# A change to a kernel

A Trainium2 kernel in raw Bass. Each change is traced through the code before it is run; then its result is given, and at the end why.

## The inputs

The reference program's inputs, by name, type and shape:

~~~text
x: float32 [64, 128, 256]
ctx_1024: float32 [64, 128, 256]
g_xattn: float32 [2]
g_ffn: float32 [2]
L0_ffn_w1: float32 [1024, 256]
L0_ffn_conv_w: float32 [1024, 1, 3]
L0_ffn_conv_b: float32 [1024]
L0_ffn_w2: float32 [256, 1024]
L1_xattn_Wq: float32 [256, 256]
L1_xattn_Wk: float32 [256, 256]
L1_xattn_Wv: float32 [256, 256]
L1_ffn_gate_weight: float32 [8, 256]
L1_ffn_e_score_correction_bias: float32 [8]
L1_ffn_gate_proj: float32 [8, 128, 256]
L1_ffn_up_proj: float32 [8, 128, 256]
L1_ffn_down_proj: float32 [8, 256, 128]
~~~

## The kernel

This version passes the check below. Parts that the changes do not touch are left out, as marked.

~~~python
from contextlib import ExitStack
import concourse.bass as bass
from concourse import mybir
F32 = mybir.dt.float32
F16 = mybir.dt.float16
ALU = mybir.AluOpType
ACT = mybir.ActivationFunctionType
AX = mybir.AxisListType
P = 128
TILES = 64
D = 256
DC = D // P
# ... lines 13 to 18 stand in the diff
UNROLL = 8
HID = 1024
HC = HID // P
GT = 4
GROUPS = TILES // GT
GW = GT * P
EXPERTS = 8
EGROUPS = 4
TOP = 2
WS = 32.0
# ... lines 29 to 31 left out
def reach(engine, semaphore, value):
    if isinstance(value, int) and value <= 0:
        return
    engine.wait_ge(semaphore, value)
# ... lines 36 to 45 left out
def inside(t, count):
    return not isinstance(t, int) or 0 <= t < count
class Shared:
    pass
def load_stage(nc, io, m, sem):
# ... lines 51 to 59 left out
    with nc.Block() as block:
        @block.sync
        def _(sp):
            for c in range(chunks):
                sp.dma_start(m.x[:, c * per:(c + 1) * per, :], x_view[:, c * per:(c + 1) * per, :]).then_inc(x_in[c], 16)
            for c in range(chunks):
                sp.dma_start(m.ctx[:, c * per:(c + 1) * per, :], ctx_view[:, c * per:(c + 1) * per, :]).then_inc(ctx_in[c], 16)
            sp.wait_ge(ctx_in[0], 16)
        @block.scalar
        def _(act):
            act.dma_start(m.gates[:, 0:2], io["g_xattn"].rearrange("(a n) -> a n", a=1).broadcast_to([P, 2])).then_inc(gates_in, 16)
            act.dma_start(m.gates[:, 2:4], io["g_ffn"].rearrange("(a n) -> a n", a=1).broadcast_to([P, 2])).then_inc(gates_in, 16)
            act.wait_ge(gates_in, 32)
            nc.scalar.activation(m.tanh_gates[:, :], m.gates[:, :], ACT.Tanh).then_inc(tanh_made, 1)
            act.wait_ge(tanh_made, 1)
        @block.gpsimd
        def _(pool):
            nc.gpsimd.memset(m.ident32[:, :], 1.0).then_inc(const_made, 1)
            pool.wait_ge(const_made, 1)
            nc.gpsimd.affine_select(out=m.ident32[:, :], in_=m.ident32[:, :], pattern=[[-1, P]], compare_op=ALU.is_equal,
                                    fill=0.0, base=0, channel_multiplier=1).then_inc(const_made, 1)
            pool.wait_ge(const_made, 2)
            nc.gpsimd.tensor_copy(m.ident16[:, :], m.ident32[:, :]).then_inc(const_made, 1)
            nc.gpsimd.memset(m.ones32[:, :], 1.0).then_inc(const_made, 1)
            pool.wait_ge(const_made, 4)
        @block.vector
        def _(dve):
            for c in range(chunks):
                dve.wait_ge(x_in[c], 16)
                with dve.Fori(c * per // UNROLL, (c + 1) * per // UNROLL) as j:
                    for u in range(UNROLL):
                        nc.vector.bn_stats(m.stats[:, j * UNROLL + u, :], m.x[:, j * UNROLL + u, :])
def deviation_stage(nc, m, sem, name, start_loads=None):
# ... lines 93 to 96 left out
    with nc.Block() as block:
        if start_loads is not None:
            @block.sync
            def _(sp):
                start_loads(sp)
        @block.vector
        def _(dve):
            even_mean, even_dev, odd_mean, odd_dev = (m.stats[:, :, k] for k in (1, 2, 4, 5))
            nc.vector.tensor_tensor(m.mean2[:, :], even_mean, odd_mean, ALU.add).then_inc(joined, 1)
            nc.vector.tensor_tensor(m.root[:, :], even_mean, odd_mean, ALU.subtract).then_inc(joined, 1)
            nc.vector.tensor_tensor(m.rstd2[:, :], even_dev, odd_dev, ALU.add).then_inc(joined, 1)
            dve.wait_ge(joined, 3)
            nc.vector.tensor_scalar(m.mean2[:, :], m.mean2[:, :], 0.5, None, ALU.mult).then_inc(joined, 1)
            nc.vector.scalar_tensor_tensor(out=m.root[:, :], in0=m.root[:, :], scalar=D / 4.0, in1=m.root[:, :],
                                           op0=ALU.mult, op1=ALU.mult).then_inc(joined, 1)
            dve.wait_ge(joined, 5)
            nc.vector.tensor_tensor(m.rstd2[:, :], m.rstd2[:, :], m.root[:, :], ALU.add).then_inc(joined, 1)
            dve.wait_ge(joined, 6)
            nc.vector.tensor_scalar(m.rstd2[:, :], m.rstd2[:, :], 1.0 / D, LN_EPS, ALU.mult, ALU.add).then_inc(biased, 1)
            dve.wait_ge(rooted, 1)
            nc.vector.reciprocal(m.rstd2[:, :], m.root[:, :]).then_inc(inverted, 1)
            dve.wait_ge(inverted, 1)
        @block.scalar
        def _(act):
            act.wait_ge(biased, 1)
            nc.scalar.activation(m.root[:, :], m.rstd2[:, :], ACT.Sqrt).then_inc(rooted, 1)
def projection_weights(nc, io, m, w_hi, w_lo, psum, make_spread, sem):
    with ExitStack() as ctx:
# ... lines 125 to 128 left out
        def start_loads(sp):
            for n, name in enumerate(("L1_xattn_Wq", "L1_xattn_Wk", "L1_xattn_Wv")):
                sp.dma_start(raw[:, n, :, :], io[name].rearrange("(c p) d -> p c d", p=P)).then_inc(loaded, 16)
        deviation_stage(nc, m, sem, "deviation", start_loads)
        block = ctx.enter_context(nc.Block())
        @block.vector
        def _(dve):
            dve.wait_ge(loaded, 48)
            dve.wait_ge(hi_ok, 1)
            nc.vector.scalar_tensor_tensor(out=lo[:], in0=raw[:], scalar=WS, in1=hi[:], op0=ALU.mult, op1=ALU.subtract).then_inc(lo_ok, 1)
            for n in range(4):
                dve.wait_ge(turned, n + 1)
                dst = (w_hi, w_lo)[n // 2][:, n % 2, :]
                nc.vector.tensor_copy(dst, psum[n % 2][:, 0:6 * P]).then_inc(copied, 1)
            dve.wait_ge(copied, 4)
        @block.scalar
        def _(act):
            act.wait_ge(loaded, 48)
            nc.scalar.activation(hi[:], raw[:], ACT.Copy, scale=WS).then_inc(hi_ok, 1)
        @block.gpsimd
        def _(pool):
            make_spread(pool)
        @block.tensor
        def _(pe):
            for n in range(4):
                pe.wait_ge((hi_ok, lo_ok)[n // 2], 1)
                reach(pe, copied, n - 1)
                src = (hi, lo)[n // 2]
                for k in range(6):
# ... lines 158 to 172 stand in the diff
            return ctx.enter_context(nc.psum_tensor(f"a{layer}_{name}", [P, 2048 // (4 if dt == F32 else 2)], dt))
        turn = [bank("turn0", F16), bank("turn1", F16)]
        spread = sb("spread", [P, PAIRS, P], F16)
        spread_made = sem("spread_made")
        def make_spread(pool):
            nc.gpsimd.memset(spread[:], scale * scale).then_inc(spread_made, 1)
            pool.wait_ge(spread_made, 1)
            nc.gpsimd.affine_select(out=spread[:], in_=spread[:], pattern=[[-1, PAIRS], [0, P]],
                                    compare_op=ALU.is_equal, fill=0.0, base=0, channel_multiplier=1).then_inc(spread_made, 1)
            pool.wait_ge(spread_made, 2)
            nc.gpsimd.affine_select(out=spread[:], in_=spread[:], pattern=[[-1, PAIRS], [0, P]],
                                    compare_op=ALU.not_equal, fill=scale * scale, base=-SLOT, channel_multiplier=1).then_inc(spread_made, 1)
            pool.wait_ge(spread_made, 3)
        if layer:
            w_hi, w_lo = sb("w_hi", [P, DC, 3 * D], F16), sb("w_lo", [P, DC, 3 * D], F16)
            projection_weights(nc, io, m, w_hi, w_lo, turn, make_spread, sem)
        else:
            deviation_stage(nc, m, sem, "deviation")
        score = [bank(f"score{n}") for n in range(1 if layer else 2)]
# ... lines 192 to 241 stand in the diff
                    make_spread(pool)
        with nc.Block() as block:
            if layer:
                @block.sync
                def _(sp):
                    sp.wait_ge(cl_ok, 3 * EXPERTS)
# ... lines 248 to 253 stand in the diff
                    reach(pe, neg_ok, t + 1)
                    nc.tensor.transpose(score[-1][:, :].bitcast(F16)[:, 0:P], neg_max[:, u % 2, :, :].rearrange("p r n -> p (r n)"),
                                        m.ident16[:, :]).then_inc(m_turn, 1)
                def do_scores(t, u, g, after_turn):
                    if g == 0:
                        reach(pe, q_copied, t + 1)
                        reach(pe, k_copied, t + 1)
                    reach(pe, max_ok, t * NG + (g + 1 - len(score)))
                    if g == len(score) - 1 and after_turn:
# ... lines 263 to 269 left out
                def do_scores_t(t, u, g):
                    if g == 0:
                        reach(pe, m_copied, t + 1)
                    reach(pe, exp_ok, t * NG + (g - 1))
                    for k in range(HG):
                        h, half = head_of(g, k)
                        r = SLOT * half
                        dst = score_t[g % 2][:, k * P:(k + 1) * P]
                        nc.tensor.matmul(dst, k_turned[r:r + SLOT, u % 4, h // 2, :], q_turned[r:r + SLOT, u % 4, h // 2, :],
                                         start=True, stop=False)
# ... lines 280 to 302 stand in the diff
                                                   m.ident16[:, :])
                    last.then_inc(signal, 1)
                def turn_q(i, t, u):
                    reach(pe, ql_ok, t + 1)
                    if layer and inside(i - 1, TILES):
                        reach(pe, s_copied, i)
                    else:
                        reach(pe, q_copied, t)
                    turn_stack(turn[0], q_stack[:, u % 2, :, :, :], q_turn)
                def turn_k(t, u):
                    reach(pe, kl_ok, t + 1)
                    reach(pe, k_copied, t)
                    turn_stack(turn[1], k_stack[:, u % KR, :, :, :], k_turn)
                if layer:
                    parts = ((0, w_hi), (0, w_lo), (2, w_hi))
                    def project(dst, first, cols, u, source, signal):
                        for n, (part, w) in enumerate(parts):
                            for c in range(DC):
# ... lines 321 to 329 stand in the diff
                    uT, uS, uE, uV = ((u - lag) % UNROLL for lag in (TL, SL, EL, VL))
                    if run_exps:
                        turn_maxima(i - EL, uE)
                    if run_project:
                        reach(pe, s_copied, i)
# ... lines 335 to 348 stand in the diff
                            reach(pe, cl_ok, i + 1)
                            if run_turn:
                                reach(pe, q_copied, i - (TL - 1))
                            else:
                                reach(pe, s_copied, i)
                            for n in range(4 * DC):
                                last = nc.tensor.transpose(turn[0][:, n * P:(n + 1) * P],
                                                           split[:, u % 2, n // DC, (n % DC) * P:(n % DC + 1) * P], m.ident16[:, :])
                            last.then_inc(s_turn, 1)
                        if run_values and g == 3:
                            for values_g in range(NG):
                                do_values(i - VL, uV, values_g)
                        if run_exps:
                            do_scores_t(i - EL, uE, g)
                        if g == (1 if layer else 2) and run_turn:
                            turn_k(i - TL, uT)
                run_steps(pe, step, UNROLL, head, TILES, last_lag)
            @block.vector
            def _(dve):
                def take_max(t, g):
                    reach(dve, scores_ok, t * NG + (g + 1))
                    nc.vector.tensor_reduce(maxes[:, g * HG:(g + 1) * HG],
# ... lines 371 to 399 stand in the diff
                    if layer and inside(i - 2, TILES):
# ... lines 401 to 428 stand in the diff
                        take_max(i - SL, 3)
                        reach(dve, max_ok, (i - SL) * NG + NG)
                        nc.vector.tensor_scalar(neg_max[:, uS % 2, :, 0:PAIRS].rearrange("p r (a k) -> p r a k", k=HG),
                                                maxes[:, :].rearrange("p (a r k) -> p r a k", r=2, k=HG), -1.0 / (scale * scale), None,
                                                ALU.mult).then_inc(neg_ok, 1)
# ... lines 434 to 447 stand in the diff
                nc.scalar.preload_act_table(ACT.Exp)
                def do_exp(t, u, g):
# ... lines 450 to 459 stand in the diff
                    if not layer and isinstance(i, int) and i == head - 1:
                        for loaded in m.ctx_in[1:]:
                            act.wait_ge(loaded, 16)
                    if inside(i, TILES):
                        if layer:
# ... lines 465 to 472 stand in the diff
                        nc.scalar.activation(q_stack[:, (u - 1) % 2, :, 0:2, :], twice(q_ps[:, 0:D]), ACT.Relu).then_inc(qh_ok, 1)
                    if run_exps:
                        do_exp(i - EL, uE, 0)
# ... lines 476 to 485 stand in the diff
                        reach(act, k_turn, i - (TL - 1))
                        nc.scalar.activation(k_turned[:, (u - TL) % 4, :, :], turn[1][:, :].rearrange("p (n k) -> p n k", k=P), ACT.Copy).then_inc(k_copied, 1)
                    if run_exps:
# ... lines 489 to 504 stand in the diff
                            nc.gpsimd.tensor_tensor(split[:, u % 2, 3, :], m.ctx[:, i, :], split[:, u % 2, 1, :],
# ... lines 506 to 519 stand in the diff
    with ExitStack() as ctx:
        def sem(name):
            return ctx.enter_context(nc.semaphore(f"b_{name}"))
        def sb(name, shape, dt=F32):
            return ctx.enter_context(nc.sbuf_tensor(f"b_{name}", shape, dt))
        def bank(name, dt=F32):
            return ctx.enter_context(nc.psum_tensor(f"b_{name}", [P, 2048 // (4 if dt == F32 else 2)], dt))
        turn = [bank("turn0", F16), bank("turn1", F16)]
        hid = [bank("hid0"), bank("hid1")]
        out = [bank("out0"), bank("out1")]
# ... lines 530 to 537 left out
        with ExitStack() as prep:
# ... lines 539 to 545 left out
            def start_loads(sp):
                sp.dma_start(raw[0][:].rearrange("p (c d) -> p c d", c=HC), io["L0_ffn_w1"].rearrange("(c p) d -> p c d", p=P)).then_inc(w1_in, 16)
                sp.dma_start(raw[1][:].rearrange("p (c d) -> p c d", c=DC), io["L0_ffn_w2"].rearrange("(c p) d -> p c d", p=P)).then_inc(w_in, 16)
                with nc.allow_non_contiguous_dma(reason="small"):
                    sp.dma_start(taps[:], io["L0_ffn_conv_w"].rearrange("(c p) a k -> p c (a k)", p=P)).then_inc(taps_in, 16)
                    sp.dma_start(conv_b[:], io["L0_ffn_conv_b"].rearrange("(c p) -> p c", p=P)).then_inc(taps_in, 16)
# ... lines 552 to 554 left out
            def _(pe):
                pe.wait_ge(rows_ok, 2)
                nc.tensor.matmul(peaks[:, 0:2], m.ones32[:, :], rows[:, :], start=True, stop=True).then_inc(total_ok, 1)
                pe.wait_ge(chain, 13)
                for n in range(4):
                    reach(pe, copied, n - 1)
                    for k in range(8):
                        q = (n % 2) * 8 + k
                        a, b = (q % HC, q // HC) if n < 2 else (q % DC, q // DC)
                        width = D if n < 2 else HID
                        last = nc.tensor.transpose(turn[n % 2][:, k * P:(k + 1) * P],
                                                   tern[n // 2][:, a * width + b * P:a * width + (b + 1) * P], m.ident16[:, :])
                    last.then_inc(turned, 1)
            @block.vector
            def _(dve):
# ... lines 570 to 575 left out
                nc.vector.tensor_reduce(rows[:, 0:1], raw[0][:], AX.X, ALU.add, apply_absolute_value=True).then_inc(rows_ok, 1)
                dve.wait_ge(w_in, 16)
                nc.vector.tensor_reduce(rows[:, 1:2], raw[1][:], AX.X, ALU.add, apply_absolute_value=True).then_inc(rows_ok, 1)
# ... lines 579 to 591 left out
                for n in range(4):
                    dve.wait_ge(turned, n + 1)
                    dst = w1t[:, n % 2, :] if n < 2 else w2t[:, 4 * (n % 2):4 * (n % 2) + 4, :].rearrange("p c d -> p (c d)")
                    nc.vector.tensor_copy(dst, turn[n % 2][:, :]).then_inc(copied, 1)
                dve.wait_ge(copied, 4)
        normed = sb("normed", [P, GT, D])
# ... lines 598 to 611 left out
        (norm_ok, in_ok, deq_ok, hi_ok, lo_ok, t_turn, t_copied, hid_ok, tap_r, tap_l, conv_ok, hidden_ok,
         peak_ok, peak_turn, mid_ok, diag_ok, spread_ok, mult_ok, ints_ok, out_ok, fin_ok) = (sem(n) for n in (
             "norm_ok", "in_ok", "deq_ok", "hi_ok", "lo_ok", "t_turn", "t_copied", "hid_ok", "tap_r", "tap_l", "conv_ok",
             "hidden_ok", "peak_ok", "peak_turn", "mid_ok", "diag_ok", "spread_ok", "mult_ok", "ints_ok", "out_ok", "fin_ok"))
        with nc.Block() as block:
            @block.tensor
            def _(pe):
# ... lines 619 to 628 left out
                def second_product(t, half):
# ... lines 630 to 637 left out
                    if half == 1:
                        last.then_inc(out_ok, 1)
# ... lines 640 to 668 left out
            def _(dve):
                def convolve(t, u, c):
                    reach(dve, tap_l, t * HC + (c + 1))
                    dst = hidden[:, u % 2, c, :].rearrange("p (t k) -> p t k", k=P)[:, :, 0:P - 1]
                    nc.vector.scalar_tensor_tensor(out=dst, in0=hid[c % 2][:, :].rearrange("p (t k) -> p t k", k=P)[:, :, 1:P],
                                                   scalar=taps[:, c, 2:3], in1=dst, op0=ALU.mult, op1=ALU.add).then_inc(tap_r, 1)
                def largest(t, u, half):
                    last = half == 1
                    reach(dve, hidden_ok, t * HC + (HC if last else HC // 2))
                    dst = peak_half if last else peak_t
                    src = hidden[:, u % 2, half * HC // 2:(half + 1) * HC // 2, :].rearrange("p c k -> p k c")
                    nc.vector.tensor_reduce(dst[:, :], src, AX.X, ALU.max, apply_absolute_value=True).then_inc(peak_ok, 1)
# ... lines 681 to 683 left out
                def rescale(t, u, c):
                    if c == POOL_CHUNKS:
                        reach(dve, scales_ok, t + 1)
                    nc.vector.tensor_tensor(hidden[:, u % 2, c, :], hidden[:, u % 2, c, :], scales[:, :], ALU.mult).then_inc(mult_ok, 1)
                def round_hidden(t, u, n):
# ... lines 689 to 695 left out
                    nc.vector.tensor_scalar(ints[:, c, :], hidden[:, u % 2, c, :], MAGIC, MAGIC, ALU.add, ALU.subtract).then_inc(ints_ok, 1)
                def token_scales(t, u):
# ... lines 698 to 702 left out
                    nc.vector.reciprocal(scale_mid[:], peak_mid[:]).then_inc(mid_ok, 1)
# ... lines 704 to 738 left out
                def step(j, u):
                    for c in range(HC + 2):
                        if c < HC and inside(j - 1, GROUPS):
                            convolve(j - 1, u - 1, c)
                        if c == 1 and inside(j - 3, GROUPS):
                            t = j - 3
                            reach(dve, out_ok, t + 1)
                            for k in range(GT):
                                x = m.x[:, t * GT + k, :]
                                last = nc.vector.scalar_tensor_tensor(out=x, in0=out[k // 2][:, (k % 2) * D:(k % 2 + 1) * D],
# ... lines 749 to 771 left out
            def _(act):
                nc.scalar.preload_act_table(ACT.Silu)
                def split(j):
# ... lines 775 to 805 left out
            def _(pool):
                def step(j, u):
                    for c in range(HC):
                        if inside(j - 1, GROUPS):
# ... lines 810 to 812 left out
                            dst = hidden[:, (u - 1) % 2, c, :].rearrange("p (t k) -> p t k", k=P)[:, :, 1:P]
# ... lines 814 to 833 left out
def expert_stage(nc, io, m):
    lag, head = 2, 2
    with ExitStack() as ctx:
        def sem(name):
            return ctx.enter_context(nc.semaphore(f"e_{name}"))
        def sb(name, shape, dt=F32):
            return ctx.enter_context(nc.sbuf_tensor(f"e_{name}", shape, dt))
        def bank(name, dt=F32):
            return ctx.enter_context(nc.psum_tensor(f"e_{name}", [P, 2048 // (4 if dt == F32 else 2)], dt))
# ... lines 843 to 845 left out
        wt = {name: sb(f"{name}_t", [P, 2, DC, EXPERTS * P], F16) for name in ("gate", "up")}
# ... lines 847 to 853 left out
        with ExitStack() as prep:
# ... lines 855 to 866 left out
            def _(pool):
# ... lines 868 to 882 left out
            def _(act):
                for n in range(4):
                    if n < 3:
                        act.wait_ge(loaded[n], 16 if n < 2 else 32)
                        nc.scalar.activation(hi[n][:], raw[n], ACT.Copy, scale=WS).then_inc(hi_made, 1)
                    for c in range(DC if n else 0):
                        act.wait_ge(hi_turned, 2 * (n - 1) + c + 1)
                        dst, blocks = turned_to(n - 1, 0, c)
                        nc.scalar.activation(dst, blocks(turn[c][:, :]), ACT.Copy).then_inc(hi_copied, 1)
                act.wait_ge(hi_copied, 6)
            @block.vector
            def _(dve):
                for n in range(4):
# ... lines 896 to 900 left out
                    for c in range(DC if n else 0):
                        dve.wait_ge(lo_turned, 2 * (n - 1) + c + 1)
                        dst, blocks = turned_to(n - 1, 1, c)
# ... lines 904 to 913 left out
            def _(pe):
                for n in range(3):
                    for part, (made, turned, copied, dst, src) in enumerate((
                            (hi_made, hi_turned, hi_copied, turn, hi), (lo_made, lo_turned, lo_copied, turn_lo, lo))):
                        pe.wait_ge(made, n + 1)
                        for c in range(DC):
                            reach(pe, copied, 2 * n + c - 1)
                            for e in range(EXPERTS):
                                last = nc.tensor.transpose(dst[c][:, e * P:(e + 1) * P], src[n][:, e, c * P:(c + 1) * P], m.ident16[:, :])
                            last.then_inc(turned, 1)
        normed = sb("normed", [P, GT, D])
# ... lines 925 to 945 left out
        with nc.Block() as block:
            @block.sync
            def _(sp):
                view = io["out"].rearrange("b s d -> s b d")
                def step(j, u):
                    if inside(j - 2, GROUPS):
                        t = j - 2
                        reach(sp, fin_ok, t + 1)
                        sp.dma_start(view[:, (t * GT):(t * GT) + GT, :] if isinstance(t, int) else view[:, bass.ds(t * GT, GT), :],
                                     m.x[:, (t * GT):(t * GT) + GT, :] if isinstance(t, int) else m.x[:, bass.ds(t * GT, GT), :]).then_inc(stored, 16)
                run_steps(sp, step, 2, head, GROUPS, lag)
                sp.wait_ge(stored, 16 * GROUPS)
            @block.tensor
            def _(pe):
# ... lines 960 to 967 left out
                def down(t, e):
# ... lines 969 to 972 left out
                    for k in range(GT):
                        dst = out[k // 2][:, (k % 2) * D:(k % 2 + 1) * D]
# ... lines 975 to 1031 left out
            def _(dve):
# ... lines 1033 to 1084 left out
                def step(j, u):
# ... lines 1086 to 1091 left out
                    for e in range(EXPERTS):
                        if inside(j - 1, GROUPS):
                            expert(j - 1, u - 1, e)
                        if e == 0 and inside(j - 2, GROUPS):
                            t = j - 2
                            reach(dve, down_ok, t * EXPERTS + EXPERTS)
                            for k in range(GT):
                                x = m.x[:, t * GT + k, :]
                                last = nc.vector.scalar_tensor_tensor(out=x, in0=out[k // 2][:, (k % 2) * D:(k % 2 + 1) * D],
# ... lines 1101 to 1114 left out
            def _(act):
# ... lines 1116 to 1137 left out
            def _(pool):
                def step(j, u):
                    if inside(j, GROUPS):
                        reach(pool, hi_ok, j + 1)
                        nc.gpsimd.tensor_tensor(n_parts[:, 1, :, :], normed[:], n_parts[:, 0, :, :], ALU.subtract).then_inc(lo_ok, 1)
                    for e in range(EXPERTS):
                        if inside(j - 1, GROUPS):
                            reach(pool, ahi_ok, (j - 1) * EXPERTS + (e + 1))
                            nc.gpsimd.tensor_tensor(a_parts[:, e % 2, 1, :], act3[:, e % 2, :], a_parts[:, e % 2, 0, :],
                                                    ALU.subtract).then_inc(alo_ok, 1)
                run_steps(pool, step, 2, head, GROUPS, lag)
def build_program(nc, io):
    with ExitStack() as ctx:
        m = Shared()
        def sb(name, shape, dt=F32):
            return ctx.enter_context(nc.sbuf_tensor(name, shape, dt))
        def sem(name):
            return ctx.enter_context(nc.semaphore(name))
        m.x = sb("x", [P, TILES, D])
        m.gates, m.tanh_gates = sb("gates", [P, 4]), sb("tanh_gates", [P, 4])
        m.ident32, m.ident16 = sb("ident32", [P, P]), sb("ident16", [P, P], F16)
        m.ones32 = sb("ones32", [P, P])
        m.stats = sb("stats", [P, TILES, 6])
        m.mean2 = sb("mean", [P, TILES])
        m.root = sb("root", [P, TILES])
        m.rstd2 = sb("rstd", [P, TILES])
        m.rstd, m.mean = m.rstd2[:, :], m.mean2[:, :]
        m.router_raw, m.router_bias = sb("router_raw", [P, DC, EXPERTS]), sb("router_bias", [P, EXPERTS])
        m.ctx = sb("ctx", [P, TILES, D])
# ... lines 1167 to 1170 left out
        m.rstd, m.mean = (v[:, :].rearrange("p (j k) -> p j k", k=GT) for v in (m.rstd2, m.mean2))
        bitnet_stage(nc, io, m)
        m.rstd, m.mean = m.rstd2[:, :], m.mean2[:, :]
        attention_stage(nc, io, m, 1, sem)
        deviation_stage(nc, m, sem, "dev3")
        m.rstd, m.mean = (v[:, :].rearrange("p (j k) -> p j k", k=GT) for v in (m.rstd2, m.mean2))
# ... lines 1177 to 1195 left out
~~~

## The check

Each version is built for the chip and then run in the instruction-level simulator with its race detector on. The run must end, and the outputs must be finite and agree with the reference within bounds. A version can fail by a data race, a semaphore race, a deadlock, NaN or inf, wrong values, a read of memory that it has not written, or a refusal by the build. The simulator fills memory that was never written with NaN and refuses most reads of bytes that still belong to an earlier tile.

## Change 1, to the kernel above

~~~diff
--- before.py
+++ after.py
@@ -13,6 +13,7 @@
 HEADS = 16
 DH = D // HEADS
 SLOT = 4 * DH
+VW = 2 * DH
 HG = 4
 NG = HEADS // HG
 PAIRS = HEADS // 2
@@ -158,15 +159,24 @@
                     last = nc.tensor.transpose(psum[n % 2][:, k * P:(k + 1) * P],
                                                src[:, k // 2, k % 2, (n % 2) * P:(n % 2 + 1) * P], m.ident16[:, :])
                 last.then_inc(turned, 1)
+def recycle(nc, held):
+    nc.clear_and_free_semaphores(held)
+    with nc.Block() as block:
+        @block.sync
+        def _(sp):
+            sp.nop()
 def attention_stage(nc, io, m, layer, sem_scope):
     L = layer
     scale = WS if layer else 1.0
     TL, SL, EL, VL = (n + L for n in (1, 2, 3, 4))
-    last_lag = 1 + VL
+    FL, last_lag = VL + 1, VL + 2
     head = UNROLL * (-(-last_lag // UNROLL))
     with ExitStack() as ctx:
+        held = []
+        ctx.callback(recycle, nc, held)
         def sem(name):
-            return ctx.enter_context(nc.semaphore(f"a{layer}_{name}"))
+            held.append(nc.alloc_semaphore(f"a{layer}_{name}"))
+            return held[-1]
         def sb(name, shape, dt):
             return ctx.enter_context(nc.sbuf_tensor(f"a{layer}_{name}", shape, dt))
         def bank(name, dt=F32):
@@ -192,50 +202,49 @@
         score_t = [bank("score_t0"), bank("score_t1")]
         out = bank("out")
         if layer:
-            q_ps, kv_ps = bank("q_ps"), bank("kv_ps")
+            q_ps, kv_ps, out_t = bank("q_ps"), bank("kv_ps"), out
         else:
-            unread = bank("unread")
-        KR, NR = (2, 1) if layer else (UNROLL, 2)
+            out_t = bank("out_t")
+        KR, VR = 2, (4 if layer else UNROLL)
         q_stack = sb("q_stack", [P, 2, HEADS, 4, DH], F16)
         k_stack = sb("k_stack", [P, KR, HEADS, 4, DH], F16)
         q_turned = sb("q_turned", [P, 4, HEADS // 2, P], F16)
         k_turned = sb("k_turned", [P, 4, HEADS // 2, P], F16)
-        normed = sb("normed", [P, NR, D], F32)
-        exp32 = sb("exp32", [P, NG, HG * P], F32)
-        exp_hi = sb("exp_hi", [P, 2, NG, HG, P], F16)
-        exp_lo = sb("exp_lo", [P, 2, NG, HG, P], F16)
+        normed = sb("normed", [P, 2, D], F32)
+        v_pad = sb("v_pad", [P, VR, HEADS, VW], F32)
+        exp32 = sb("exp32", [P, 2, NG, HG * P], F32)
+        out_t_sb = sb("out_t_sb", [P, NG, P], F32)
         maxes = sb("maxes", [P, HEADS], F32)
         neg_max = sb("neg_max", [P, 2, 2, SLOT], F16)
         neg_max_t = sb("neg_max_t", [P, 2, P], F16)
         rsum = sb("rsum", [P, HEADS], F32)
-        mixed = sb("mixed", [P, HEADS, DH], F32)
+        mixed = sb("mixed", [P, 2, D], F32)
         gate = sb("gate", [P, 1], F32)
         if layer:
             split = sb("split", [P, 2, 4, D], F16)
             split_t = sb("split_t", [P, 2, 4 * DC, P], F16)
-            v_hi = sb("v_hi", [P, UNROLL, HEADS, DH + 1], F16)
-            v_lo = sb("v_lo", [P, UNROLL, HEADS, DH], F16)
         made, nf_ok, qh_ok, ql_ok, kh_ok, kl_ok = (sem(n) for n in ("made", "nf_ok", "qh_ok", "ql_ok", "kh_ok", "kl_ok"))
         q_turn, k_turn, m_turn = sem("q_turn"), sem("k_turn"), sem("m_turn")
         q_copied, k_copied, m_copied = sem("q_copied"), sem("k_copied"), sem("m_copied")
         scores_ok, max_ok, neg_ok = sem("scores_ok"), sem("max_ok"), sem("neg_ok")
-        scores_t_ok, exp_ok, exp_lo_ok = sem("scores_t_ok"), sem("exp_ok"), sem("exp_lo_ok")
-        values_ok, out_read, fin_ok = sem("values_ok"), sem("out_read"), sem("fin_ok")
+        scores_t_ok, exp_ok, v_ok = sem("scores_t_ok"), sem("exp_ok"), sem("v_ok")
+        values_ok, evicted, out_ok, rsum_ok, out_read, fin_ok = (sem(n) for n in (
+            "values_ok", "evicted", "out_ok", "rsum_ok", "out_read", "fin_ok"))
         if layer:
             nh_ok, nl_ok, ch_ok, cl_ok = sem("nh_ok"), sem("nl_ok"), sem("ch_ok"), sem("cl_ok")
-            s_turn, s_copied, q_proj, kv_proj, vl_ok = sem("s_turn"), sem("s_copied"), sem("q_proj"), sem("kv_proj"), sem("vl_ok")
+            s_turn, s_copied, q_proj, kv_proj = sem("s_turn"), sem("s_copied"), sem("q_proj"), sem("kv_proj")
         with nc.Block() as block:
             @block.vector
             def _(dve):
                 nc.vector.memset(q_stack[:, :, :, 3, :], 0.0).then_inc(made, 1)
                 nc.vector.memset(neg_max[:], 0.0).then_inc(made, 1)
                 nc.vector.memset(k_stack[:, :, :, 3, :], 0.0).then_inc(made, 1)
-                dve.wait_ge(made, 3)
+                nc.vector.memset(v_pad[:], 0.0).then_inc(made, 1)
+                dve.wait_ge(made, 4)
                 nc.vector.memset(k_stack[:, :, :, 3, 0:1], 1.0).then_inc(made, 1)
+                nc.vector.memset(v_pad[:, :, :, DH:DH + 1], 1.0).then_inc(made, 1)
                 nc.vector.tensor_scalar(gate[:], m.tanh_gates[:, layer:layer + 1], 1.0 / scale, None, ALU.mult).then_inc(made, 1)
-                if layer:
-                    nc.vector.memset(v_hi[:, :, :, DH:DH + 1], 1.0).then_inc(made, 1)
-                dve.wait_ge(made, 5 + L)
+                dve.wait_ge(made, 7)
             if not layer:
                 @block.gpsimd
                 def _(pool):
@@ -248,6 +257,7 @@
                     load_experts(nc, sp, io, m)
             heads = lambda ap: ap.rearrange("p (h d) -> p h d", h=HEADS)
             twice = lambda ap: ap.rearrange("p (h a d) -> p h a d", h=HEADS, a=1).broadcast_to([P, HEADS, 2, DH])
+            block_of = lambda g: 2 * (g % 2) + g // 2
             @block.tensor
             def _(pe):
                 def turn_maxima(t, u):
@@ -280,23 +290,26 @@
                         last = nc.tensor.matmul(dst, spread[r:r + SLOT, h // 2, :], neg_max_t[r:r + SLOT, u % 2, :], start=False, stop=True)
                     last.then_inc(scores_t_ok, 1)
                 def do_values(t, u, g):
-                    reach(pe, exp_lo_ok, t * NG + (g + 1))
+                    reach(pe, exp_ok, t * NG + (g + 1))
                     if g == 0:
-                        reach(pe, out_read, t)
+                        reach(pe, v_ok, t + 1)
+                        if layer:
+                            reach(pe, out_read, t)
+                        else:
+                            reach(pe, evicted, t)
                     for k in range(HG):
                         h, _ = head_of(g, k)
-                        c = h * (DH + 1)
-                        dst = out
-                        if layer:
-                            vh, vl = v_hi[:, u, h, :], v_lo[:, u, h, :]
-                        else:
-                            one = k_stack[:, u, h, :, :].rearrange("p a d -> p (a d)")
-                            vh, vl = one[:, 2 * DH:3 * DH + 1], one[:, DH:2 * DH]
-                        nc.tensor.matmul(dst[:, c:c + DH + 1], exp_hi[:, u % 2, g, k, :], vh, start=True, stop=False)
-                        nc.tensor.matmul(dst[:, c:c + DH], exp_hi[:, u % 2, g, k, :], vl, start=False, stop=False)
-                        last = nc.tensor.matmul(dst[:, c:c + DH + 1], exp_lo[:, u % 2, g, k, :], vh, start=False, stop=True)
+                        last = nc.tensor.matmul(out_t[VW * k:VW * (k + 1), block_of(g) * P:(block_of(g) + 1) * P], v_pad[:, u % VR, h, :],
+                                                exp32[:, u % 2, g, k * P:(k + 1) * P], start=True, stop=True)
                     if g == NG - 1:
                         last.then_inc(values_ok, 1)
+                def turn_out(t):
+                    reach(pe, evicted, t + 1)
+                    if not layer:
+                        reach(pe, out_read, t)
+                    for n in range(NG):
+                        last = nc.tensor.transpose(out[:, n * P:(n + 1) * P], out_t_sb[:, n, :], m.ident32[:, :])
+                    last.then_inc(out_ok, 1)
                 def turn_stack(dst, stack, signal):
                     for n in range(PAIRS):
                         last = nc.tensor.transpose(dst[:, n * P:(n + 1) * P], stack[:, 2 * n:2 * n + 2, :, :].rearrange("p h a d -> p (h a d)"),
@@ -321,9 +334,6 @@
                                 last = nc.tensor.matmul(dst[:, 0:cols], split_t[:, u % 2, (part + source) * DC + c, :],
                                                         w[:, c, first:first + cols], start=(n == 0 and c == 0), stop=(n == 2 and c == DC - 1))
                         last.then_inc(signal, 1)
-                def keep_busy():
-                    for n in range(2):
-                        nc.tensor.matmul(unread[:, :], m.ident16[:, :], spread[:, 0:HG, :].rearrange("p n k -> p (n k)"), start=True, stop=True)
                 def step(i, u):
                     run_turn, run_scores, run_exps, run_values = (inside(i - lag, TILES) for lag in (TL, SL, EL, VL))
                     run_project = layer and inside(i - 1, TILES)
@@ -335,14 +345,14 @@
                         reach(pe, ql_ok, i - 1)
                         project(q_ps, 0, D, (u - 1) % UNROLL, 0, q_proj)
                     for g in range(NG):
-                        if not layer and g % 2 == 0:
-                            keep_busy()
                         if run_scores:
                             do_scores(i - SL, uS, g, run_exps)
+                        if g == 0 and inside(i - FL, TILES):
+                            turn_out(i - FL)
                         if g == 1 and run_turn:
                             turn_q(i, i - TL, uT)
                         if g == 2 and run_project:
-                            reach(pe, vl_ok, i - 1)
+                            reach(pe, v_ok, i - 1)
                             project(kv_ps, D, 2 * D, (u - 1) % UNROLL, 1, kv_proj)
                         if g == 3 and layer and inside(i, TILES):
                             reach(pe, nl_ok, i + 1)
@@ -371,29 +381,21 @@
                                             score[g % len(score)][:, :].rearrange("p (h k) -> p h k", h=HG),
                                             AX.X, ALU.max).then_inc(max_ok, 1)
                 def step(i, u):
-                    run_stats = inside(i - 1 - VL, TILES)
                     run_front, run_project = inside(i, TILES), layer and inside(i - 1, TILES)
-                    run_turn, run_scores, run_exps, run_values = (inside(i - lag, TILES) for lag in (TL, SL, EL, VL))
-                    uT, uS, uE, uV = ((u - lag) % UNROLL for lag in (TL, SL, EL, VL))
+                    run_turn, run_scores, run_exps, run_fin = (inside(i - lag, TILES) for lag in (TL, SL, EL, FL))
+                    uT, uS, uE, uF = ((u - lag) % UNROLL for lag in (TL, SL, EL, FL))
                     if run_exps:
                         reach(dve, m_turn, i - (EL - 1))
                         nc.vector.tensor_copy(neg_max_t[:, uE % 2, :], score[-1][:, :].bitcast(F16)[:, 0:P]).then_inc(m_copied, 1)
-                    if run_stats:
-                        t = i - (1 + VL)
-                        reach(dve, out_read, t + 1)
-                        nc.vector.scalar_tensor_tensor(out=m.x[:, t, :], in0=mixed[:].rearrange("p h d -> p (h d)"), scalar=gate[:, 0:1],
-                                                       in1=m.x[:, t, :], op0=ALU.mult, op1=ALU.add).then_inc(fin_ok, 1)
                     if run_front:
                         if layer:
-                            reach(dve, nh_ok, i)
-                            reach(dve, nl_ok, i)
+                            reach(dve, nh_ok, i - 1)
+                            reach(dve, nl_ok, i - 1)
                         else:
                             reach(dve, qh_ok, i - 1)
                             reach(dve, ql_ok, i - 1)
-                        nc.vector.tensor_scalar(normed[:, u % NR, :], m.x[:, i, :], m.mean[:, bass.ds(i, 1)], m.rstd[:, bass.ds(i, 1)],
+                        nc.vector.tensor_scalar(normed[:, u % 2, :], m.x[:, i, :], m.mean[:, bass.ds(i, 1)], m.rstd[:, bass.ds(i, 1)],
                                                 ALU.subtract, ALU.mult).then_inc(nf_ok, 1)
-                    if run_stats:
-                        reach(dve, fin_ok, t * 3 + 2)
                     if run_scores:
                         reach(dve, neg_ok, i - SL)
                         take_max(i - SL, 0)
@@ -401,28 +403,30 @@
                         reach(dve, kh_ok, i - 1)
                         nc.vector.scalar_tensor_tensor(out=k_stack[:, (u - 2) % 2, :, 1, :], in0=heads(kv_ps[:, 0:D]), scalar=0.0,
                                                        in1=k_stack[:, (u - 2) % 2, :, 0, :], op0=ALU.max, op1=ALU.subtract).then_inc(kl_ok, 1)
-                        nc.vector.scalar_tensor_tensor(out=v_lo[:, (u - 2) % UNROLL, :, :], in0=heads(kv_ps[:, D:2 * D]), scalar=0.0,
-                                                       in1=v_hi[:, (u - 2) % UNROLL, :, 0:DH], op0=ALU.max, op1=ALU.subtract).then_inc(vl_ok, 1)
+                        reach(dve, values_ok, i - 5)
+                        nc.vector.tensor_scalar(v_pad[:, (u - 2) % VR, :, 0:DH], heads(kv_ps[:, D:2 * D]), 0.0, gate[:, 0:1],
+                                                ALU.max, ALU.mult).then_inc(v_ok, 1)
                     if run_project:
                         reach(dve, qh_ok, i)
                         nc.vector.scalar_tensor_tensor(out=q_stack[:, (u - 1) % 2, :, 2, :], in0=heads(q_ps[:, 0:D]), scalar=0.0,
                                                        in1=q_stack[:, (u - 1) % 2, :, 0, :], op0=ALU.max, op1=ALU.subtract).then_inc(ql_ok, 1)
                     if run_scores:
                         take_max(i - SL, 1)
-                    if run_stats:
-                        nc.vector.bn_stats(m.stats[:, t, :], m.x[:, t, :]).then_inc(fin_ok, 1)
+                    if run_fin:
+                        t = i - FL
+                        reach(dve, out_ok, t + 1)
+                        sums = out[:, :].rearrange("p (n d) -> p n d", d=VW)
+                        nc.vector.reciprocal(rsum[:, :], sums[:, :, DH]).then_inc(rsum_ok, 1)
                     if run_turn:
                         reach(dve, q_turn, i - (TL - 1))
                         nc.vector.tensor_copy(q_turned[:, uT % 4, :, :], turn[0][:, :].rearrange("p (n k) -> p n k", k=P)).then_inc(q_copied, 1)
-                    if run_front:
-                        if layer:
-                            reach(dve, nh_ok, i + 1)
-                            nc.vector.tensor_tensor(split[:, u % 2, 2, :], normed[:, u % NR, :], split[:, u % 2, 0, :],
-                                                    ALU.subtract).then_inc(nl_ok, 1)
-                        else:
-                            reach(dve, qh_ok, i + 1)
-                            nc.vector.tensor_tensor(q_stack[:, u % 2, :, 2, :], heads(normed[:, u % NR, :]), q_stack[:, u % 2, :, 0, :],
-                                                    ALU.subtract).then_inc(ql_ok, 1)
+                    if run_fin:
+                        reach(dve, rsum_ok, t + 1)
+                        reach(dve, fin_ok, t - 1)
+                        nc.vector.tensor_tensor(mixed[:, uF % 2, :].rearrange("p (n r d) -> p r n d", r=2, d=DH),
+                                                out[:, :].rearrange("p (r n d) -> p r n d", r=2, d=VW)[:, :, :, 0:DH],
+                                                rsum[:, :].rearrange("p (r n) -> p r n", r=2)[:, :, :, None].broadcast_to([P, 2, PAIRS, DH]),
+                                                ALU.mult).then_inc(out_read, 1)
                     if run_scores:
                         take_max(i - SL, 2)
                     if run_scores:
@@ -434,14 +438,10 @@
                     if layer and run_front:
                         reach(dve, s_turn, i + 1)
                         nc.vector.tensor_copy(split_t[:, u % 2, :, :], turn[0][:, :].rearrange("p (n k) -> p n k", k=P)).then_inc(s_copied, 1)
-                    if run_values:
-                        t = i - VL
-                        reach(dve, values_ok, t + 1)
-                        sums = out[:, 0:HEADS * (DH + 1)].rearrange("p (h d) -> p h d", h=HEADS)
-                        nc.vector.reciprocal(rsum[:, :], sums[:, :, DH]).then_inc(fin_ok, 1)
-                        reach(dve, fin_ok, t * 3 + 1)
-                        nc.vector.tensor_tensor(mixed[:], sums[:, :, 0:DH], rsum[:, :, None].broadcast_to([P, HEADS, DH]),
-                                                ALU.mult).then_inc(out_read, 1)
+                    if inside(i - last_lag, TILES):
+                        t = i - last_lag
+                        reach(dve, fin_ok, t + 1)
+                        nc.vector.bn_stats(m.stats[:, t, :], m.x[:, t, :])
                 run_steps(dve, step, UNROLL, head, TILES, last_lag)
             @block.scalar
             def _(act):
@@ -450,10 +450,7 @@
                     reach(act, scores_t_ok, t * NG + (g + 1))
                     if g == 0:
                         reach(act, values_ok, t - 1)
-                    reach(act, exp_lo_ok, t * NG + (g - NG + 1))
-                    nc.scalar.activation(exp32[:, g, :], score_t[g % 2][:, :], ACT.Exp, scale=DH ** -0.5 / (scale * scale))
-                    nc.scalar.activation(exp_hi[:, u % 2, g, :, :].rearrange("p h q -> p (h q)"), score_t[g % 2][:, :],
-                                         ACT.Exp, scale=DH ** -0.5 / (scale * scale)).then_inc(exp_ok, 1)
+                    nc.scalar.activation(exp32[:, u % 2, g, :], score_t[g % 2][:, :], ACT.Exp, scale=DH ** -0.5 / (scale * scale)).then_inc(exp_ok, 1)
                 def step(i, u):
                     run_exps = inside(i - EL, TILES)
                     uE = (u - EL) % UNROLL
@@ -465,8 +462,8 @@
                             reach(act, s_turn, i - 1)
                             nc.scalar.activation(split[:, u % 2, 1, :], m.ctx[:, i, :], ACT.Copy).then_inc(ch_ok, 1)
                         else:
-                            reach(act, values_ok, i - 7)
-                            nc.scalar.activation(k_stack[:, u, :, 0:3:2, :], twice(m.ctx[:, i, :]), ACT.Copy).then_inc(kh_ok, 1)
+                            reach(act, k_turn, i - 1)
+                            nc.scalar.activation(k_stack[:, u % KR, :, 0:3:2, :], twice(m.ctx[:, i, :]), ACT.Copy).then_inc(kh_ok, 1)
                     if layer and inside(i - 1, TILES):
                         reach(act, q_proj, i)
                         reach(act, k_turn, i - 2)
@@ -476,10 +473,10 @@
                     if inside(i, TILES):
                         reach(act, nf_ok, i + 1)
                         if layer:
-                            nc.scalar.activation(split[:, u % 2, 0, :], normed[:, u % NR, :], ACT.Copy).then_inc(nh_ok, 1)
+                            nc.scalar.activation(split[:, u % 2, 0, :], normed[:, u % 2, :], ACT.Copy).then_inc(nh_ok, 1)
                         else:
                             reach(act, q_turn, i - 1)
-                            nc.scalar.activation(q_stack[:, u % 2, :, 0:2, :], twice(normed[:, u % NR, :]), ACT.Copy).then_inc(qh_ok, 1)
+                            nc.scalar.activation(q_stack[:, u % 2, :, 0:2, :], twice(normed[:, u % 2, :]), ACT.Copy).then_inc(qh_ok, 1)
                     if run_exps:
                         do_exp(i - EL, uE, 1)
                     if inside(i - TL, TILES):
@@ -489,16 +486,18 @@
                         do_exp(i - EL, uE, 2)
                     if layer and inside(i - 1, TILES):
                         reach(act, kv_proj, i)
-                        nc.scalar.activation(k_stack[:, (u - 1) % 2, :, 0:3:2, :], twice(kv_ps[:, 0:D]), ACT.Relu)
-                        reach(act, values_ok, i - 7)
-                        nc.scalar.activation(v_hi[:, (u - 1) % UNROLL, :, 0:DH], heads(kv_ps[:, D:2 * D]), ACT.Relu).then_inc(kh_ok, 1)
+                        nc.scalar.activation(k_stack[:, (u - 1) % 2, :, 0:3:2, :], twice(kv_ps[:, 0:D]), ACT.Relu).then_inc(kh_ok, 1)
                     if run_exps:
                         do_exp(i - EL, uE, 3)
+                    if inside(i - VL, TILES):
+                        t = i - VL
+                        reach(act, values_ok, t + 1)
+                        reach(act, out_ok, t)
+                        nc.scalar.activation(out_t_sb[:].rearrange("p n k -> p (n k)"), out_t[:, :], ACT.Copy).then_inc(evicted, 1)
                 run_steps(act, step, UNROLL, head, TILES, last_lag)
             @block.gpsimd
             def _(pool):
                 def step(i, u):
-                    uE = (u - EL) % UNROLL
                     if inside(i, TILES):
                         if layer:
                             reach(pool, ch_ok, i + 1)
@@ -506,14 +505,21 @@
                                                     ALU.subtract).then_inc(cl_ok, 1)
                         else:
                             reach(pool, kh_ok, i + 1)
-                            nc.gpsimd.tensor_tensor(k_stack[:, u, :, 1, :], heads(m.ctx[:, i, :]), k_stack[:, u, :, 0, :],
+                            nc.gpsimd.tensor_tensor(k_stack[:, u % KR, :, 1, :], heads(m.ctx[:, i, :]), k_stack[:, u % KR, :, 0, :],
                                                     ALU.subtract).then_inc(kl_ok, 1)
-                    if inside(i - EL, TILES):
-                        for g in range(NG):
-                            reach(pool, exp_ok, (i - EL) * NG + (g + 1))
-                            nc.gpsimd.tensor_tensor(exp_lo[:, uE % 2, g, :, :].rearrange("p h q -> p (h q)"), exp32[:, g, :],
-                                                    exp_hi[:, uE % 2, g, :, :].rearrange("p h q -> p (h q)"),
-                                                    ALU.subtract).then_inc(exp_lo_ok, 1)
+                            nc.gpsimd.tensor_tensor(v_pad[:, u % VR, :, 0:DH], heads(m.ctx[:, i, :]),
+                                                    gate[:, 0:1, None].broadcast_to([P, HEADS, DH]), ALU.mult).then_inc(v_ok, 1)
+                            reach(pool, qh_ok, i + 1)
+                            nc.gpsimd.tensor_tensor(q_stack[:, u % 2, :, 2, :], heads(normed[:, u % 2, :]), q_stack[:, u % 2, :, 0, :],
+                                                    ALU.subtract).then_inc(ql_ok, 1)
+                    if layer and inside(i, TILES):
+                        reach(pool, nh_ok, i + 1)
+                        nc.gpsimd.tensor_tensor(split[:, u % 2, 2, :], normed[:, u % 2, :], split[:, u % 2, 0, :],
+                                                ALU.subtract).then_inc(nl_ok, 1)
+                    if inside(i - FL, TILES):
+                        t = i - FL
+                        reach(pool, out_read, t + 1)
+                        nc.gpsimd.tensor_tensor(m.x[:, t, :], m.x[:, t, :], mixed[:, (u - FL) % 2, :], ALU.add).then_inc(fin_ok, 1)
                 run_steps(pool, step, UNROLL, head, TILES, last_lag)
 def bitnet_stage(nc, io, m):
     lag, head = 3, 4
~~~

### Trace

1. The hunks in order.
- Constants: `VW = 2 * DH` = 32.
- `recycle`: attention semaphores come from `nc.alloc_semaphore` and are cleared and freed on exit, followed by a nop Block. `FL = VL + 1`, `last_lag = VL + 2`.
- Buffers: `unread`, `exp_hi`, `exp_lo`, `v_hi`, `v_lo` go. `v_pad`, `out_t_sb`, bank `out_t` (layer 0) arrive; `exp32`, `normed`, `mixed` have two slots; `KR` = 2.
- Semaphores: `v_ok`, `evicted`, `out_ok`, `rsum_ok` are new; `exp_lo_ok`, `vl_ok` go. `made` is waited to 7.
- TensorE: `do_values` writes transposed results by column tile; `turn_out` is new; `keep_busy` goes.
- VectorE: the finish is split into reciprocal and multiply; `bn_stats` runs at `last_lag`; the layer 1 V write goes to `v_pad`.
- ScalarE: one exp per group; an eviction of `out_t`; changed waits on `k_stack`.
- GpSimd: the low parts of q, k and split, `v_pad` in layer 0, and the residual add.

2. Banks. Layer 0: turn0, turn1, score0, score1, score_t0, score_t1, out, out_t = 8. Layer 1: turn0, turn1, score0, score_t0, score_t1, out, q_ps, kv_ps = 8. Both fit. SBUF for the changed buffers in layer 1: old 1024+8192+8192+8192+1024+4352+4096 = 35072 bytes; new 2048+8192+16384+2048+2048 = 30720. Layer 0: old 16384+2048+24576+1024 = 44032; new 4096+2048+16384+16384+2048+2048 = 43008. Both shrink.

3. Initialisation. `made` reaches 4 after the four memsets and is waited for, so the 1.0 columns cannot race the full `v_pad` memset. Three more increments give 7 in both layers, all from VectorE. `v_pad` columns 17..31 stay 0 and column 16 stays 1, because later writes cover only `0:DH`. Every byte read by a matmul is written.

4. Are the value matmuls legal? The stationary `v_pad[:, u % VR, h, :]` is [128, 32] fp32, moving is [128, 128] fp32, output is partitions 32k..32k+31 and 128 columns of one bank. The Trainium skill's TensorE page puts an M=32 output at `32j:32j+32`, and 96 is among the allowed starts. Each product has `start=True, stop=True` and nothing accumulates across products. By the PSUM page a first matmul clears bits in its bank and quadrant but not data, so blocks from earlier g survive. All 4 blocks by 4 quadrants are filled before `values_ok`.

5. Is the head order right? `maxes` rearranged as `(a r k)` means g = 2a + r, with pair 4a + k and half r, which fits head h = 2(4a+k)+r. `head_of` itself is left out. `block_of(g)` = 2r + a, so after `turn_out` the 32-wide field number is 4(2r+a)+k = 8r + pair. `out` read as `(r n d)` has r-major then pair, and `mixed` as `(n r d)` places head 2n + r. For g=3, k=2: block 3, field 14 = 8+6, head 13. `rsum` follows the same r n order. The scale: layer 1 values carry WS, and `gate` is tanh/WS, multiplied into V but not into the ones column. The final add is x + mixed, which matches the old gate multiply.

6. The multiply's access patterns: the output has free strides 16, 32, 1 (three dims), in0 is PSUM and in1 is SBUF, so there is a single PSUM tensor input. Three free dims match the 3-D tensor_tensor layout. The operands of GpSimd's changed instructions (`m.ctx`, `gate`, `normed`, `q_stack`, `k_stack`, `v_pad`, `split`, `mixed`, `m.x`) are all SBUF. The eviction and reciprocal use ScalarE and VectorE on PSUM, which both may read.

7. `exp32` slot reuse: `do_exp(t)` waits `values_ok` >= t-1, so tile t-2 has been consumed. The removed `exp_lo_ok` wait guarded the single-slot `exp32` read by GpSimd, and that reader is gone. `score_t` is guarded by `exp_ok` >= 4t+g-1, meaning group g-2 was read by its only activation.

8. `v_pad` in layer 0: does anything order GpSimd's write of tile i over tile i-8? It waits `kh_ok` >= i+1. ScalarE issued that increment at step i, after its step i-1 eviction waited `values_ok` >= i-4. For i=20 that is 16, covering tiles 0..15, and tile 12 is the one replaced. Ordered. Readers wait `v_ok` >= t+1. In layer 1 tile i-2 replaces tile i-6, and `reach(dve, values_ok, i - 5)` covers tile i-6 exactly. Slots agree: write (i-2)%4, read (u-5)%8%4.

9. `k_stack` in layer 0 with two slots: ScalarE waits `k_turn` >= i-1, so tile i-2 is transposed; GpSimd inherits this through `kh_ok`. `q_stack` part 2 moves to GpSimd after `qh_ok` >= i+1, itself behind `q_turn` >= i-1. `normed` slot i%2 waits for i-1 of both readers in both layers. In layer 1, `split` part 2 inherits `s_turn` >= i-1 through `nh_ok`, since ScalarE waited for it earlier in the step.

10. `kv_ps` in layer 1: the projection of tile i-1 waits `v_ok` >= i-1. VectorE's V write of tile i-2 follows its wait on `kh_ok` >= i-1, so ScalarE's read is finished. The K low part precedes V on the same queue, and VectorE is strict FIFO.

11. The output path. Layer 1 shares one bank: values(t) waits `out_read` >= t, `turn_out(t)` waits `evicted` >= t+1, the reciprocal waits `out_ok` >= t+1. Writers and readers alternate. In layer 0 values(t) waits `evicted` >= t and `turn_out(t)` waits `out_read` >= t. `out_t_sb` is rewritten after `out_ok` >= t. The multiply waits `rsum_ok` >= t+1, and `mixed` waits `fin_ok` >= t-1, freeing tile t-2. `bn_stats` waits `fin_ok` >= t+1 for the x write.

12. Does layer 1 deadlock? Take step 20 (lags TL 2, SL 3, EL 4, VL 5, FL 6). TensorE g=0: `turn_out(14)` needs `evicted` 15, made by ScalarE at the end of step 19 from values(14). VectorE then does reciprocal(14), needs `q_turn` 19 from TensorE g=1, and multiplies, giving `out_read` 15. TensorE g=2 needs take_max 1, issued before the reciprocal; g=3 needs take_max 2, issued after the multiply. values(15) needs `out_read` 15, present. ScalarE's exp g=3 follows the values on TensorE, then eviction(15) has `out_ok` 15. GpSimd's add(14) is behind `nl_ok` of step 20, which needs only `nh_ok`. No cycle. Step 0 waits are non-positive and skipped. Layer 0 step 20: `ql_ok` 20 comes from GpSimd step 19, whose previous add needs VectorE step 18. No cycle.

13. Trip ends: `last_lag` is 6 and 7, `head` 8 both times, so every lag is in range when i is symbolic. The tail reaches 63 + `last_lag` through `run_steps`, which is left out.

14. `recycle`: the callback is registered first and so runs last, after every attention Block closed. Each semaphore has increments from one engine. The nop Block separates the clear from later use; the emitted order of the clear and the barriers is not printed, and the Trainium skill does not say.

15. No fault was found. The riskiest access is GpSimd's `v_pad` write in layer 0 with no direct wait on the values, closed by ScalarE's `reach(act, values_ok, t + 1)` one step before `kh_ok`. What remains is the semaphore clearing and the builder's acceptance of fp32 column tiles. The forecast is a pass.

Verdict before the run: it passes the check (chance of passing: 84 in 100).

### Result

The version passed the check. It also gave the right result on a Trainium2 chip.

## Why change 1 passed

A near version failed with a semaphore race:

~~~text
SemaphoreRace: SP (I-3966) increments semaphore 122:b_w1_in from 0 to 16 but is not ordered after Pool (I-3962), which cleared it: on hardware the increment may land before that and be discarded.
~~~

From that version to this one:

~~~diff
--- before.py
+++ after.py
@@ -160,4 +160,10 @@
                                                src[:, k // 2, k % 2, (n % 2) * P:(n % 2 + 1) * P], m.ident16[:, :])
                 last.then_inc(turned, 1)
+def recycle(nc, held):
+    nc.clear_and_free_semaphores(held)
+    with nc.Block() as block:
+        @block.sync
+        def _(sp):
+            sp.nop()
 def attention_stage(nc, io, m, layer, sem_scope):
     L = layer
@@ -168,5 +174,5 @@
     with ExitStack() as ctx:
         held = []
-        ctx.callback(lambda: nc.clear_and_free_semaphores(held))
+        ctx.callback(recycle, nc, held)
         def sem(name):
             held.append(nc.alloc_semaphore(f"a{layer}_{name}"))
~~~

The weakest place is the return of the attention semaphores. On exit `recycle` calls `nc.clear_and_free_semaphores(held)`, and later stages allocate semaphores again. The near version made that call alone. There the checker found SP (I-3966) raising `122:b_w1_in` from 0 to 16 with nothing ordering it after Pool (I-3962), which had cleared it. The increment belongs to the bitnet weight load, `.then_inc(w1_in, 16)`, the first transfer in its `start_loads`, and no wait is printed ahead of it there. Number 122 is likely one that layer 0 had just freed.

The only difference in this version is the Block holding `sp.nop()` after the clear. Likely its closing synchronisation makes SP wait for Pool before SP reaches the next stage. The code printed does not show what a Block emits, but the two runs isolate its effect. The deciding rule comes from the message: an increment not ordered after a clear may land first and be discarded. The load's 16 would then be missing for a waiter.

In the data path, layer 0's `v_pad` write on GpSimd is held by `kh_ok`, which ScalarE raises after its `reach(act, values_ok, t + 1)` of the step before. Layer 1 has the direct `reach(dve, values_ok, i - 5)`.

The trace in hindsight. The forecast was right, but step 15 ranked the layer 0 `v_pad` write as the riskiest access, while the near version's failure lay in the semaphore clear. Step 14 looked at the right place, named the nop Block as what stands between clear and reuse, and left its effect open; that part rested on a guess about what the builder emits. The result settles that doubt, and also whether the build accepts fp32 column tiles. Steps 8, 11 and 12 carry the data and deadlock argument, and their counts hold on recount. Step 13 rested on `run_steps`, which is left out. One sentence of step 12 is false as written: not every step 0 wait is non-positive, since `reach(act, nf_ok, i + 1)` waits for 1 there. Such a wait is met by the same step's work on another engine (here VectorE's `normed` write), so the conclusion of no cycle stands.

To carry over. When a stage clears and frees semaphores for later stages to reuse, check that every engine that may increment a reused number is ordered after the clear, including a queue whose first act in the next stage is a transfer with no wait before it.
